# A change to a kernel

A Trainium2 kernel in raw Bass. Each change is traced through the code before it is run; then its result is given, and at the end why.

## The inputs

From the reference program:

~~~python
kernel_name = 'mk_conv_seq_d1_conv_nhwc512_08b3f2'
_drawn_inputs = setup_inputs
def setup_inputs(seed: int = 0):
    np.random.seed(seed)
    _w = jnp.asarray
    def _rec_inputs():
        import jax
        import jax.numpy as jnp
        _gk = jax.random.key(seed)
        x = 7.22e-05 + 1 * jax.random.normal(jax.random.fold_in(_gk, 1), (16, 32, 32, 512), jnp.float32)
        return x
    x = _rec_inputs()
    def _L0_conv_setup():
        import jax, jax.numpy as jnp
        import numpy as np
        CH = 512
        HEADS = 8
        HEAD_CH = 64
        HIDDEN = HEADS * HEAD_CH
        GROUPS = 32
        EPS = 1e-05
        def group_norm(x, scale, offset):
            b, h, w, c = x.shape
            xg = x.reshape(b, h, w, GROUPS, c // GROUPS)
            mean = jnp.mean(xg, axis=(1, 2, 4), keepdims=True)
            var = jnp.var(xg, axis=(1, 2, 4), keepdims=True)
            xg = (xg - mean) * jax.lax.rsqrt(var + EPS)
            return xg.reshape(b, h, w, c) * scale + offset
        key = jax.random.key(seed)
        ks = jax.random.split(key, 6)
        x = jax.random.normal(ks[0], (16, 32, 32, CH), dtype=jnp.float32)
        gn_scale = jnp.ones((CH,), dtype=jnp.float32)
        gn_offset = jnp.zeros((CH,), dtype=jnp.float32)
        w_qkv = jax.random.normal(ks[1], (CH, 3 * HIDDEN), dtype=jnp.float32) * 0.02
        w_out = jax.random.normal(ks[2], (HIDDEN, CH), dtype=jnp.float32) * 0.02
        b_out = jax.random.normal(ks[3], (CH,), dtype=jnp.float32) * 0.02
        return {'x': x, 'gn_scale': gn_scale, 'gn_offset': gn_offset, 'w_qkv': w_qkv, 'w_out': w_out, 'b_out': b_out}
    _L0_conv_all = _L0_conv_setup()
    _L0_conv_in = {k: v for k, v in _L0_conv_all.items() if k in ('gn_scale', 'gn_offset', 'w_qkv', 'w_out', 'b_out', )}
    del _L0_conv_all
    return {
        "x": x,
        "L0_conv_gn_scale": _L0_conv_in["gn_scale"],
        "L0_conv_gn_offset": _L0_conv_in["gn_offset"],
        "L0_conv_w_qkv": _L0_conv_in["w_qkv"],
        "L0_conv_w_out": _L0_conv_in["w_out"],
        "L0_conv_b_out": _L0_conv_in["b_out"],
    }
def setup_inputs(seed=0):
    import zlib
    import numpy as np
    out = dict(_drawn_inputs(seed))
    spreads = {'L0_conv_gn_scale': (1.0, 0.6), 'L0_conv_gn_offset': (0.0, 0.742)}
    factors = {'L0_conv_b_out': 3.014}
    for name, (base, spread) in spreads.items():
        noise = np.random.default_rng([zlib.crc32(name.encode()), seed]).standard_normal(out[name].shape)
        drawn = base * np.exp(spread * noise) if base else spread * noise
        out[name] = jnp.asarray(drawn.astype(out[name].dtype))
    for name, factor in factors.items():
        out[name] = (out[name] * factor).astype(out[name].dtype)
    return out
~~~

## The kernel

This version passes the check below. Parts that the changes do not touch are left out, as marked.

~~~python
import numpy as np
import concourse.bass as bass
from concourse import mybir
from contextlib import ExitStack
F32, F16, I32 = mybir.dt.float32, mybir.dt.float16, mybir.dt.int32
ACT = mybir.ActivationFunctionType
ALU = mybir.AluOpType
AX = mybir.AxisListType
P = 128
B, TOK, CH = 16, 1024, 512
HEADS, HD = 8, 64
GROUP = 16
EPS = 1e-5
CC = CH // P
TB = TOK // P
HALF = 512
VW = 130
LO = HD + 1
PV_COLS = 3 * (LO + HD) + LO
UNITS = 64
TOP = 2.0 ** 14
ROWC = 2.0 ** 15
PLACED = 6 * 16
SHIFT_UP = 8 * float(np.log(2.0))
EXPONENT = 0x7F800000
RSQRT_GUESS = float(0x5F3759DF)
NEWTON = 3
PIECES = 2 * CC
NORMED_MAX = float(GROUP * TOK) ** 0.5
Q_SCALE, K_SCALE, V_SCALE = 3, 4, 5
DVE_STEPS = 7
TOPS_PER_W = [3, 2, 3, 2, 3, 2, 2, 1]
def head_slot(pair, hh):
    return (pair % 2) * 2 + hh
def rows_of(hh):
    return slice(hh * HD, hh * HD + HD)
def v_slot(head):
    return head + 4 if head < 4 else head - 4
def head_tops(pair, hh):
    maxima = [("max", pair, hh, qb, kh) for qb in range(TB) for kh in range(2)]
    return maxima[:10] + [("shift", pair, hh, 0)] + maxima[10:] + [("shift", pair, hh, 1)]
def top_uses(step, u, last=False):
    w, hh = u % 8, u // 8
    if last and step == 3 and hh == 1:
        return []
    done = sum(TOPS_PER_W[:w])
    return head_tops(*((step, 1) if hh == 0 else ((step + 1) % 4, 0)))[done:done + TOPS_PER_W[w]]
TOPS_SINCE_SHIFT = (7, sum(TOPS_PER_W[:4]))
SIDE = [
    {0: "qk", 1: ("ot", 2, 0), 2: "qk", 3: ("ot", 2, 1), 4: "qk", 5: "qk", 6: ("ot", 3, 0),
     7: ("ot", 3, 1), 8: "out", 10: "out", 12: "out", 13: "out", 14: "out", 15: "out"},
    {0: "qk", 1: "xt", 2: "qk", 3: "xt", 4: "qk", 5: "xt", 6: "qk", 7: "xt", 8: "xt", 9: "xt", 10: "xt",
     11: "xt", 13: "out", 14: "out"},
    {0: ("ot", 0, 0), 1: ("ot", 0, 1), 2: "mean", 3: "qk", 4: "var", 5: "qk", 6: "qk", 7: "qk", 12: "v",
     13: "v", 14: "v"},
    {0: "qk", 1: ("ot", 1, 0), 2: "qk", 3: ("ot", 1, 1), 4: "qk", 5: "qk", 8: "v", 10: "v", 12: "v",
     13: "v", 14: "v"},
]
TOPS_AHEAD = [[1, 0], [0, 0]]
TOP_PLACES = [[(1, 2, 3), (2, 2, 3)], [(0, 1, 3), (1, 1, 3)]]
PLACE_AT = 10
SPLIT = ("qk", "v", "out")
def side_uses(step, u, first=False, last=False):
    kind = SIDE[step].get(u)
    if kind is None:
        return []
    if kind[0] == "ot":
        return [] if first and step == 0 else [kind]
    n = sum(k == kind for at, k in SIDE[step].items() if at < u)
    if kind == "qk":
        return [] if last and step == 3 else [("qk", (step + 1) % 4, "qk"[n % 2], n // 2)]
    if kind == "out":
        return [] if first else [("out", n + (list(SIDE[0].values()).count("out") if step == 1 else 0))]
    if last:
        return []
    if kind == "v":
        n += list(SIDE[2].values()).count("v") if step == 3 else 0
    return [(kind, n)]
def side_before(step, u, first=False, last=False):
    if u > 0:
        return side_uses(step, u - 1, first, last)
    return side_uses(step - 1, 15, first, last) if step > 0 else []
def follows_split(step, u, first=False, last=False):
    return any(use[0] in SPLIT for use in side_before(step, u, first, last))
def image_of(use, b, step):
    if use[0] in ("xt", "mean", "var", "v") or (use[0] == "qk" and step == 3):
        return b + 1
    if use[0] == "out" or (use[0] == "ot" and step == 0):
        return b - 1
    return b
def image_before(use, b, step, u):
    return image_of(use, b, step if u > 0 else step - 1)
SIDE_PROLOGUE = ([("xt", t) for t in range(TB)] + [("mean", 0), ("var", 0)]
                 + [("qk", 0, "qk"[i % 2], i // 2) for i in range(4)] + [("v", t) for t in range(TB)])
PROLOGUE = (SIDE_PROLOGUE[:-TB]
            + [use for t in range(TB) for use in [("v", t)] + head_tops(0, 0)[9 * t // 4:9 * (t + 1) // 4]])
EPILOGUE = [("ot", pair, half) for pair in (2, 3) for half in (0, 1)] + [("out", t) for t in range(TB)]
IMAGE_USES = [x for s in range(4) for u in range(16) for x in side_uses(s, u)]
HI_PARTS = ("qk", "v", "ot")
class Count:
    PER_IMAGE = {"side": len(IMAGE_USES), "hi": sum(x[0] in HI_PARTS for x in IMAGE_USES),
                 "top": HEADS * 18, "shifts": 2 * HEADS}
    def __init__(self, side=0, hi=0, top=0, shifts=0, mark=None):
        self.side, self.hi, self.top, self.shifts, self.top_bank = side, hi, top, shifts, 0
        self.mark = dict(mark or {"qk": 0, "v": 0, "ot": 0})
    def passed(self, use):
        if use[0] in ("max", "shift"):
            self.top = self.top + 1
            self.top_bank = 1 - self.top_bank
            if use[0] == "shift":
                self.shifts = self.shifts + 1
            return
        self.side = self.side + 1
        self.hi = self.hi + (use[0] in HI_PARTS)
        if use[0] in self.mark:
            self.mark[use[0]] = self.side
    def later(self, images):
        n = {name: images * per for name, per in self.PER_IMAGE.items()}
        then = Count(self.side + n["side"], self.hi + n["hi"], self.top + n["top"], self.shifts + n["shifts"],
                     {kind: at + n["side"] for kind, at in self.mark.items()})
        then.top_bank = self.top_bank
        return then
def wait(eng, sem, count):
    if not isinstance(count, int) or count > 0:
        eng.wait_ge(sem, count)
def conv_attention(nc, x, gamma, beta, w_qkv, w_out, b_out, out):
    x_blocks = x.rearrange("b h w c -> (b h w) c").rearrange("(n p) c -> n p c", p=P)
    out_blocks = out.rearrange("b h w c -> (b h w) c").rearrange("(n p) c -> n p c", p=P)
    ctx = ExitStack()
    with ctx:
        def sb(name, shape, dt):
            return ctx.enter_context(nc.sbuf_tensor(name, shape, dt))
        def ps(name, shape, dt):
            return ctx.enter_context(nc.psum_tensor(name, shape, dt))
        def sem(name):
            return ctx.enter_context(nc.semaphore(name))
        ident32 = sb("ident32", [P, P], F32)
        ident16 = sb("ident16", [P, P], F16)
        group_mean = sb("group_mean", [P, P], F32)
        gam = sb("gam", [P, CC], F32)
        bet = sb("bet", [P, CC], F32)
        bias = sb("bias", [P, CH], F32)
# ... lines 143 to 155 left out
        work = sb("work", [P, 6 * TOK], F32)
# ... lines 157 to 173 left out
        V = sb("V", [P, TB, 12, VW], F16)
        mx = sb("mx", [P, 2, TB, 2], F32)
        mx8 = sb("mx8", [P, TB], F32)
        ms = sb("ms", [P, 2, TB], F16)
        P32 = sb("P32", [P, 2, 2 * HALF], F32)
        Ph = sb("Ph", [P, 4, 2 * HALF], F16)
        Pl = sb("Pl", [P, 4, 2 * HALF], F16)
        pv_sum = sb("pv_sum", [P, 2, 4, LO + HD], F32)
        den = sb("den", [P, 2, 4], F32)
        O32 = sb("O32", [P, 2, TB, P], F32)
        OT = sb("OT", [P, 2, CC, TOK], F16)
        res = sb("res", [P, 4, CH], F32)
# ... lines 186 to 190 left out
        ST = ps("ST", [P, 2, 2 * HALF], F32)
        PV = ps("PV", [P, 512], F32)
        SD = ps("SD", [P, 512], F32)
        TP = ps("TP", [P, 2, 512], F32)
# ... lines 195 to 208 left out
        side_filled = sem("side_filled")
# ... lines 210 to 224 left out
        xn_lo = sem("xn_lo")
        v_moved = sem("v_moved")
        mx8_ready = sem("mx8_ready")
        shift_ready = sem("shift_ready")
        scores_ready = sem("scores_ready")
        exp_done = sem("exp_done")
        lo_dve = sem("lo_dve")
        lo_pool = sem("lo_pool")
        pv_done = sem("pv_done")
        pv_out = sem("pv_out")
        den_ready = sem("den_ready")
        o_normed = sem("o_normed")
        def wait_placed(eng, pairs):
            for hh in range(2):
                wait(eng, placed[hh], PLACED * pairs)
        block = ctx.enter_context(nc.Block())
        @block.sync
        def _(sp):
            sp.dma_start(w_stage, w_qkv.rearrange("(c p) n -> p c n", p=P)).then_inc(w_loaded, 16)
            sp.dma_start(wo_stage, w_out.rearrange("(c p) n -> p c n", p=P)).then_inc(w_loaded, 16)
            sp.dma_start(gam[:], gamma.rearrange("(c p) -> p c", p=P), allow_slow_non_contiguous=True).then_inc(w_loaded, 16)
            sp.dma_start(bet[:], beta.rearrange("(c p) -> p c", p=P), allow_slow_non_contiguous=True).then_inc(w_loaded, 16)
            sp.dma_start(bias[:], b_out.rearrange("(o c) -> o c", o=1).to_broadcast([P, CH])
                         ).then_inc(w_loaded, 16)
            def load_x(image, t, filled):
                src = x_blocks[bass.ds(sp.snap(image * TB + t), 1)].rearrange("o p c -> p (o c)")
                wait(sp, side_filled, filled)
                sp.dma_start(x_in[:, t % 2, :], src).then_inc(x_loaded[t % 2], 16)
            def load_res(image, t):
                src = x_blocks[bass.ds(sp.snap(image * TB + t), 1)].rearrange("o p c -> p (o c)")
                wait(sp, stored[t % 4], 32 * image + 16 * (t // 4))
                sp.dma_start(res[:, t % 4, :], src).then_inc(res_loaded[t % 4], 16)
            def store(image, t, drained):
                dst = out_blocks[bass.ds(sp.snap(image * TB + t), 1)].rearrange("o p c -> p (o c)")
                wait(sp, side_drained, drained)
                sp.dma_start(dst, res[:, t % 4, :]).then_inc(stored[t % 4], 16)
            def place(pair, cnt):
                sp.wait_ge(side_drained, cnt.mark["qk"])
                for hh in range(2):
                    r, other, slot = rows_of(hh), rows_of(1 - hh), head_slot(pair, hh)
                    q_hi, k_hi = QK_hi[r, pair % 2, 0, :], QK_hi[r, pair % 2, 1, :]
                    for dst, src in ((Q1[r, slot, :], q_hi), (K1[r, slot, :], k_hi),
                                     (Q1[other, slot, :], q_hi), (K1[other, slot, :], QK_lo[r, 1, :]),
                                     (Q2[r, slot, :], QK_lo[r, 0, :]), (K2[r, slot, :], k_hi)):
                        sp.dma_start(dst, src).then_inc(placed[hh], 16)
            def step(b, s, cnt, first=False, last=False):
                filled = []
                if s == 2:
                    for t in range(4):
                        load_res(b, t)
                for u in range(16):
                    for use in side_uses(s, u, first, last):
                        cnt.passed(use)
                        if use[0] == "xt":
                            filled.append(cnt.side)
                            if use[1] < TB - 2:
                                load_x(b + 1, use[1] + 2, filled[use[1]])
                        if use[0] == "out":
                            store(b - 1, use[1], cnt.side)
                            if use[1] < 4:
                                load_res(b - 1, use[1] + 4)
                    if s == 0 and u == 9 and not last:
                        load_x(b + 1, 0, cnt.side)
                        load_x(b + 1, 1, cnt.side)
                    if u == PLACE_AT and not (last and s == 3):
                        place((s + 1) % 4, cnt)
            cnt = Count()
            for use in SIDE_PROLOGUE:
                cnt.passed(use)
                if use[0] == "xt":
                    load_x(0, use[1], use[1] - 1)
                if use == ("qk", 0, "k", 1):
                    place(0, cnt)
            step(0, 0, cnt, first=True)
            step(0, 1, cnt, first=True)
            with nc.Fori(0, B - 2, engines=[sp.engine], hint_back_edge=True) as b:
                now = cnt.later(b)
                step(b, 2, now)
                step(b, 3, now)
                step(b + 1, 0, now)
                step(b + 1, 1, now)
            now = cnt.later(B - 2)
            step(B - 2, 2, now)
            step(B - 2, 3, now)
            for s in range(4):
                step(B - 1, s, now, last=True)
            for use in EPILOGUE:
                now.passed(use)
                if use[0] == "out":
                    store(B - 1, use[1], now.side)
                    if use[1] < 4:
                        load_res(B - 1, use[1] + 4)
            for t in range(4):
                sp.wait_ge(stored[t], 32 * B)
        @block.gpsimd
        def _(pool):
            nc.gpsimd.memset(ident32[:], 0.0).then_inc(const_ready, 1)
            nc.gpsimd.memset(group_mean[:], 1.0 / GROUP).then_inc(const_ready, 1)
            pool.wait_ge(const_ready, 2)
            nc.gpsimd.affine_select(out=ident32[:], in_=ident32[:], compare_op=ALU.not_equal, fill=1.0, base=0,
                                    pattern=[[-1, P]], channel_multiplier=1).then_inc(const_ready, 1)
            grouped = group_mean[:].rearrange("p (g c) -> p g c", c=GROUP)
            nc.gpsimd.affine_select(out=grouped, in_=grouped, compare_op=ALU.is_ge, fill=0.0, base=0,
                                    pattern=[[-GROUP, P // GROUP], [0, GROUP]], channel_multiplier=1
                                    ).then_inc(const_ready, 1)
            pool.wait_ge(const_ready, 4)
            nc.gpsimd.affine_select(out=grouped, in_=grouped, compare_op=ALU.is_ge, fill=0.0, base=GROUP - 1,
# ... lines 332 to 334 left out
            nc.gpsimd.partition_all_reduce(top[:, 0:3], red[:, 0:3], P, bass.bass_isa.ReduceOp.max
                                           ).then_inc(maxima_out, 1)
            pool.wait_ge(setup_done, 1)
            def newton(image):
                n = 4 * NEWTON * image
                pool.wait_ge(guess_ready, image + 1)
                for i in range(0, 4 * NEWTON, 4):
                    nc.gpsimd.tensor_tensor(nt[:, 0, :], root, root, ALU.mult).then_inc(newton_step, 1)
                    pool.wait_ge(newton_step, n + i + 1)
                    nc.gpsimd.tensor_tensor(nt[:, 1, :], nt[:, 0, :], half_v, ALU.mult).then_inc(newton_step, 1)
                    pool.wait_ge(newton_step, n + i + 2)
                    nc.gpsimd.tensor_tensor(nt[:, 0, :], three_halves, nt[:, 1, :], ALU.subtract
                                            ).then_inc(newton_step, 1)
                    pool.wait_ge(newton_step, n + i + 3)
                    nc.gpsimd.tensor_tensor(root, root, nt[:, 0, :], ALU.mult).then_inc(newton_step, 1)
                    pool.wait_ge(newton_step, n + i + 4)
            def low_xn(image, i):
                c, tokens = i % CC, bass.ts(i // CC, HALF)
                pool.wait_ge(xn_hi, PIECES * image + i + 1)
                nc.gpsimd.tensor_tensor(xn[:, 1, c, tokens], xT[:, c, tokens], xn[:, 0, c, tokens],
                                        ALU.subtract).then_inc(xn_lo, 1)
            def add_bias(image, t):
                pool.wait_ge(res_loaded[t % 4], 32 * image + 16 * (t // 4) + 16)
                nc.gpsimd.tensor_tensor(res[:, t % 4, :], res[:, t % 4, :], bias[:], ALU.add
                                        ).then_inc(res_biased, 1)
            def low_probs(b, v):
                pool.wait_ge(exp_done, UNITS * b + v + 1)
                wait(pool, pv_done, UNITS * b + v - 3)
                nc.gpsimd.tensor_tensor(Pl[:, v % 4, :], P32[:, v % 2, :], Ph[:, v % 4, :], ALU.subtract
                                        ).then_inc(lo_pool, 1)
            def normalise(b, half):
                pool.wait_ge(den_ready, 16 * b + half + 1)
                pair, hh, q = half // 4 % 4, half // 2 % 2, half % 2
                nc.gpsimd.tensor_tensor(O32[:, pair % 2, 4 * q:4 * q + 4, rows_of(hh)],
                                        pv_sum[:, half % 2, :, 0:HD],
                                        den[:, half % 2, :].unsqueeze(2).to_broadcast([P, 4, HD]), ALU.mult
                                        ).then_inc(o_normed, 1)
            LATE_BIAS = {(0, 12): 4, (0, 14): 5, (0, 15): 6, (1, 2): 7}
            def step(b, s, first=False, last=False):
                for u in range(16):
                    v = 16 * s + u
                    if v % 2 == 0 and not (first and v == 0):
                        low_probs(b, v - 1)
                    if v % 4 == 1 and not (first and v == 1):
                        normalise(b, v // 4 - 1)
                    if s == 2 and u == 5 and not last:
                        newton(b + 1)
                    if s == 2 and 8 <= u and not last:
                        low_xn(b + 1, u - 8)
                    if s == 3 and u < 4:
                        add_bias(b, u)
                    if (s, u) in LATE_BIAS and not first:
                        add_bias(b - 1, LATE_BIAS[s, u])
            newton(0)
            for i in range(PIECES):
                low_xn(0, i)
            step(0, 0, first=True)
            step(0, 1, first=True)
            with nc.Fori(0, B - 2, engines=[pool.engine], hint_back_edge=True) as b:
                step(b, 2)
                step(b, 3)
                step(b + 1, 0)
                step(b + 1, 1)
            step(B - 2, 2)
            step(B - 2, 3)
            for s in range(4):
                step(B - 1, s, last=True)
            low_probs(B - 1, UNITS - 1)
            normalise(B - 1, 15)
            for t in range(4, 8):
                add_bias(B - 1, t)
        @block.scalar
        def _(act):
            def side(use, image, cnt):
                if use[0] in HI_PARTS or use[0] == "xt":
                    act.wait_ge(side_filled, cnt.side + 1)
                if use[0] == "qk":
                    _, pair, which, half = use
                    wait_placed(act, 4 * image + pair - 1)
                    i, col = (0, Q_SCALE) if which == "q" else (1, K_SCALE)
                    nc.scalar.activation(QK_hi[:, pair % 2, i, bass.ts(half, HALF)], SD[:], ACT.Identity,
                                         scale=sc[:, col:col + 1]).then_inc(side_hi, 1)
                if use[0] == "v":
                    wait(act, v_moved, image)
                    nc.scalar.activation(V[:, use[1], 4:12, 0:HD],
                                         SD[:].rearrange("p (h d) -> p h d", d=HD), ACT.Identity,
                                         scale=sc[:, V_SCALE:V_SCALE + 1]).then_inc(side_hi, 1)
                if use[0] == "xt":
                    wait(act, xn_lo, PIECES * image)
                    wait(act, xn_hi, PIECES * image)
                    nc.scalar.activation(xT[:, :, bass.ts(use[1], P)], SD[:].rearrange("p (c n) -> p c n", c=CC),
                                         ACT.Copy).then_inc(side_drained, 1)
                if use[0] == "ot":
                    _, pair, half = use
                    nc.scalar.activation(OT[:, 0, pair, bass.ts(half, HALF)], SD[:], ACT.Copy
                                         ).then_inc(side_hi, 1)
                cnt.passed(use)
            def silu_parts(image, i):
                c, tokens = i % CC, bass.ts(i // CC, HALF)
                act.wait_ge(coef_ready, image + 1)
                wait(act, xn_f32, PIECES * image + i - 1)
                nc.scalar.activation(z[:, i % 2], xT[:, c, tokens], ACT.Identity, scale=az[:, c:c + 1],
                                     bias=bz[:, c:c + 1])
                nc.scalar.activation(th[:, i % 2], xT[:, c, tokens], ACT.Tanh, scale=ah[:, c:c + 1],
                                     bias=bh[:, c:c + 1]).then_inc(silu_ready, 1)
            def exponentials(b, v):
                act.wait_ge(scores_ready, UNITS * b + v + 1)
                if v % 2 == 0:
                    wait(act, lo_dve, 32 * b + v // 2)
                else:
                    wait(act, lo_pool, 32 * b + v // 2)
                nc.scalar.activation(P32[:, v % 2, :], ST[:, v % 2, :], ACT.Exp, scale=cns[:, 0:1])
                wait(act, pv_done, UNITS * b + v - 3)
                nc.scalar.activation(Ph[:, v % 4, :], ST[:, v % 2, :], ACT.Exp, scale=cns[:, 0:1]
                                     ).then_inc(exp_done, 1)
            def sums_out(b, half):
                act.wait_ge(pv_done, UNITS * b + 4 * half + 4)
                wait(act, o_normed, 16 * b + half - 1)
                nc.scalar.activation(pv_sum[:, half % 2].rearrange("p q c -> p (q c)")[:, 0:PV_COLS],
                                     PV[:, 0:PV_COLS], ACT.Copy).then_inc(pv_out, 1)
            def step(b, s, cnt, first=False, last=False):
                for u in range(16):
                    v = 16 * s + u
                    for use in side_before(s, u, first, last):
                        side(use, image_before(use, b, s, u), cnt)
                    exponentials(b, v)
                    if v % 4 == 1 and not (first and v == 1):
                        sums_out(b, v // 4 - 1)
                    if s == 2 and 7 <= u < 15 and not last:
                        silu_parts(b + 1, u - 7)
            cnt = Count()
            for use in PROLOGUE[:TB]:
                side(use, 0, cnt)
            act.wait_ge(wq_ready, 1)
            nc.scalar.activation(w_abs, wq[:, 0], ACT.Abs).then_inc(w_abs_ready, 1)
            act.wait_ge(setup_done, 1)
            for use in SIDE_PROLOGUE[TB:]:
                side(use, 0, cnt)
                if use[0] == "var":
                    for i in range(PIECES):
                        silu_parts(0, i)
# ... lines 476 to 488 left out
            sums_out(B - 1, 15)
            for use in EPILOGUE:
                side(use, B - 1, now)
        @block.vector
        def _(dve):
            steps = [0]
            def then(ins):
                steps[0] += 1
                ins.then_inc(setup_step, 1)
                dve.wait_ge(setup_step, steps[0])
            def scale_of(dst, inverse, size):
                n = size.shape[1]
                then(nc.vector.tensor_scalar(size, size, 1e-30, None, ALU.max))
                then(nc.vector.tensor_scalar(pw[:, 0:n].bitcast(I32), size.bitcast(I32), EXPONENT, None,
                                             ALU.bitwise_and))
                then(nc.vector.tensor_scalar(inverse, pw[:, 0:n], 1.0 / TOP, None, ALU.mult))
                then(nc.vector.reciprocal(dst, inverse))
            def side(use, image, cnt):
                kind = use[0]
                if kind == "xt":
                    cnt.passed(use)
                    return
                dve.wait_ge(side_filled, cnt.side + 1)
                if kind in HI_PARTS:
                    dve.wait_ge(side_hi, cnt.hi + 1)
                if kind == "qk":
                    _, pair, which, half = use
                    cols = bass.ts(half, HALF)
                    wait_placed(dve, 4 * image + pair)
                    i, col = (0, Q_SCALE) if which == "q" else (1, K_SCALE)
                    nc.vector.scalar_tensor_tensor(out=QK_lo[:, i, cols], in0=SD[:], scalar=sc[:, col:col + 1],
                                                   in1=QK_hi[:, pair % 2, i, cols], op0=ALU.mult,
                                                   op1=ALU.subtract).then_inc(side_drained, 1)
                if kind == "v":
                    wait(dve, v_moved, image)
                    nc.vector.scalar_tensor_tensor(
                        out=V[:, use[1], 4:12, LO:LO + HD], in0=SD[:].rearrange("p (h d) -> p h d", d=HD),
                        scalar=sc[:, V_SCALE:V_SCALE + 1], in1=V[:, use[1], 4:12, 0:HD],
                        op0=ALU.mult, op1=ALU.subtract).then_inc(side_drained, 1)
                if kind == "ot":
                    _, pair, half = use
                    cols = bass.ts(half, HALF)
                    nc.vector.tensor_tensor(OT[:, 1, pair, cols], SD[:], OT[:, 0, pair, cols],
                                            ALU.subtract).then_inc(side_drained, 1)
                if kind == "out":
                    dve.wait_ge(res_biased, TB * image + use[1] + 1)
                    nc.vector.scalar_tensor_tensor(out=res[:, use[1] % 4, :], in0=SD[:],
                                                   scalar=cns[:, 1:2], in1=res[:, use[1] % 4, :],
                                                   op0=ALU.mult, op1=ALU.add).then_inc(side_drained, 1)
                if kind == "mean":
                    n = DVE_STEPS * image
                    nc.vector.tensor_copy(gmean, SD[:, 0:CC]).then_inc(side_drained, 1)
# ... lines 541 to 545 left out
                    nc.vector.tensor_tensor(vd, dev2, mv[:, :, 1], ALU.add).then_inc(dev_ready, 1)
                if kind == "var":
                    n = DVE_STEPS * image + 2
                    nc.vector.tensor_scalar(veps, SD[:, 0:CC], EPS, None, ALU.add
# ... lines 550 to 558 left out
            def shifts(hh, half, cnt):
                blocks = slice(4 * half, 4 * half + 4)
                dve.wait_ge(top_drained, cnt.top)
                nc.vector.tensor_reduce(mx8[:, blocks], mx[:, hh, blocks], AX.X, ALU.max).then_inc(mx8_ready, 1)
                dve.wait_ge(mx8_ready, cnt.shifts + 1)
                nc.vector.tensor_scalar(ms[:, hh, blocks], mx8[:, blocks], cns[:, 3:4], -1.0 / (HD * ROWC),
                                        ALU.subtract, ALU.mult).then_inc(shift_ready, 1)
            def top_use(use, cnt):
                dve.wait_ge(top_filled, cnt.top + 1)
                if use[0] == "max":
                    _, pair, hh, qb, kh = use
                    nc.vector.reduce_max(mx[:, hh, qb, kh:kh + 1], TP[:, cnt.top_bank], AX.X
                                         ).then_inc(top_drained, 1)
                else:
                    _, pair, hh, half = use
                    r = rows_of(1 - hh)
                    nc.vector.tensor_copy(Q2[r, head_slot(pair, hh), bass.ts(half, HALF)], TP[r, cnt.top_bank]
                                          ).then_inc(top_drained, 1)
                cnt.passed(use)
                if use[0] == "max" and use[3:] in ((3, 1), (7, 1)):
                    shifts(use[2], use[3] // 4, cnt)
            def channel_stats(image, i, cnt):
                dve.wait_ge(side_drained, cnt.side)
                c, half = i // 2, i % 2
                stats = nc.vector.bn_stats(st[:, c, 6 * half:6 * half + 6], xT[:, c, bass.ts(half, HALF)])
                if i == 7:
                    stats.then_inc(bn_done, 1)
            def aggregate(image):
                for c in range(CC):
                    aggr = nc.vector.bn_aggr(mv[:, c, :], st[:, c, :])
                aggr.then_inc(chan_stats, 1)
                dve.wait_ge(chan_stats, image + 1)
            def coefficients(image):
                n = DVE_STEPS * image + 3
                dve.wait_ge(newton_step, 4 * NEWTON * (image + 1))
                nc.vector.tensor_tensor(a_c, gam[:], root, ALU.mult).then_inc(dve_step, 1)
                dve.wait_ge(dve_step, n + 1)
                nc.vector.tensor_tensor(ma_c, gmean, a_c, ALU.mult).then_inc(dve_step, 1)
                dve.wait_ge(dve_step, n + 2)
                nc.vector.tensor_tensor(b_c, bet[:], ma_c, ALU.subtract).then_inc(dve_step, 1)
                dve.wait_ge(dve_step, n + 3)
                nc.vector.tensor_scalar(ah, a_c, 0.5, None, ALU.mult)
                nc.vector.tensor_scalar(bh, b_c, 0.5, None, ALU.mult).then_inc(dve_step, 1)
                dve.wait_ge(dve_step, n + 4)
                nc.vector.tensor_scalar(az, ah, sc[:, 2:3], None, ALU.mult)
                nc.vector.tensor_scalar(bz, bh, sc[:, 2:3], None, ALU.mult).then_inc(coef_ready, 1)
            def silu(image, i):
                c, tokens = i % CC, bass.ts(i // CC, HALF)
                dve.wait_ge(silu_ready, PIECES * image + i + 1)
                nc.vector.scalar_tensor_tensor(out=xT[:, c, tokens], in0=th[:, i % 2], scalar=1.0, in1=z[:, i % 2],
                                               op0=ALU.add, op1=ALU.mult).then_inc(xn_f32, 1)
                dve.wait_ge(xn_f32, PIECES * image + i + 1)
                nc.vector.tensor_copy(xn[:, 0, c, tokens], xT[:, c, tokens]).then_inc(xn_hi, 1)
            def low_probs(b, v):
                dve.wait_ge(exp_done, UNITS * b + v + 1)
                wait(dve, pv_done, UNITS * b + v - 3)
                nc.vector.tensor_tensor(Pl[:, v % 4, :], P32[:, v % 2, :], Ph[:, v % 4, :], ALU.subtract
                                        ).then_inc(lo_dve, 1)
            def sums(b, half):
                dve.wait_ge(pv_out, 16 * b + half + 1)
                nc.vector.reciprocal(den[:, half % 2, :], pv_sum[:, half % 2, :, HD])
                nc.vector.tensor_tensor(pv_sum[:, half % 2, 0:3, 0:HD], pv_sum[:, half % 2, 0:3, 0:HD],
                                        pv_sum[:, half % 2, 0:3, LO:LO + HD], ALU.add).then_inc(den_ready, 1)
            def move_v(b, cnt):
                wait(dve, pv_done, UNITS * b)
                dve.wait_ge(side_drained, cnt.side)
                nc.vector.tensor_copy(V[:, :, 0:4, :], V[:, :, 8:12, :]).then_inc(v_moved, 1)
            def step(b, s, cnt, first=False, last=False):
                for u in range(16):
                    v = 16 * s + u
                    for use in side_before(s, u, first, last):
                        side(use, image_before(use, b, s, u), cnt)
                    tops = top_uses(s, u, last)
                    late = follows_split(s, u, first, last)
                    ahead = TOPS_AHEAD[u % 8 == 7][late]
                    for use in tops[:ahead]:
                        top_use(use, cnt)
                    if v % 2 == 1:
                        low_probs(b, v - 1)
                    for use in tops[ahead:]:
                        top_use(use, cnt)
                    if v % 4 == 1 and not (first and v == 1):
                        sums(b, v // 4 - 1)
                    if s == 0 and u == 7:
                        move_v(b, cnt)
                    if s == 1 and u >= 12 and not last:
                        channel_stats(b + 1, 2 * u - 24, cnt)
                        channel_stats(b + 1, 2 * u - 23, cnt)
                    if s == 2 and not last:
                        if u == 1:
                            aggregate(b + 1)
                        if u == 6:
                            coefficients(b + 1)
                        if u >= 8:
                            silu(b + 1, u - 8)
            nc.vector.memset(K2[:], ROWC)
            nc.vector.memset(three_halves, 1.5)
            dve.wait_ge(const_ready, 5)
            nc.vector.tensor_copy(ident16[:], ident32[:])
            dve.wait_ge(w_loaded, 16 * 5)
            then(nc.vector.tensor_reduce(red[:, 0:1], w_stage, AX.XY, ALU.max, apply_absolute_value=True))
            then(nc.vector.tensor_reduce(red[:, 1:2], wo_stage, AX.XY, ALU.max, apply_absolute_value=True))
            then(nc.vector.scalar_tensor_tensor(out=absg[:], in0=gam[:], scalar=-1.0, in1=gam[:],
                                                op0=ALU.mult, op1=ALU.max))
            then(nc.vector.scalar_tensor_tensor(out=absb[:], in0=bet[:], scalar=-1.0, in1=bet[:],
                                                op0=ALU.mult, op1=ALU.max))
            then(nc.vector.scalar_tensor_tensor(out=bound[:], in0=absg[:], scalar=NORMED_MAX, in1=absb[:],
                                                op0=ALU.mult, op1=ALU.add))
            nc.vector.tensor_reduce(red[:, 2:3], bound[:], AX.X, ALU.max).then_inc(maxima_in, 1)
            dve.wait_ge(maxima_out, 1)
            scale_of(sc[:, 0:3], inv[:, 0:3], top[:, 0:3])
            nc.vector.tensor_scalar(bound16[:], bound[:], sc[:, 2:3], None, ALU.mult)
            nc.vector.tensor_scalar(wq[:, 0], w_stage, sc[:, 0:1], None, ALU.mult).then_inc(wq_ready, 1)
            dve.wait_ge(wq_ready, 1)
            then(nc.vector.scalar_tensor_tensor(out=wq[:, 1], in0=w_stage, scalar=sc[:, 0:1], in1=wq[:, 0],
                                                op0=ALU.mult, op1=ALU.subtract))
            then(nc.vector.tensor_scalar(wo[:, 0], wo_stage, sc[:, 1:2], None, ALU.mult))
            then(nc.vector.scalar_tensor_tensor(out=wo[:, 1], in0=wo_stage, scalar=sc[:, 1:2], in1=wo[:, 0],
                                                op0=ALU.mult, op1=ALU.subtract))
            nc.vector.memset(V[:, :, :, HD:LO], 1.0)
            nc.vector.memset(V[:, :, :, VW - 1:VW], 0.0)
            cnt = Count()
            for use in PROLOGUE[:TB]:
                side(use, 0, cnt)
            for i in range(8):
                channel_stats(0, i, cnt)
            dve.wait_ge(bn_done, 1)
            aggregate(0)
            dve.wait_ge(bound_out, 1)
            for i in range(3):
                then(nc.vector.tensor_reduce(top[:, 3 + i:4 + i], bound_psum[:, i, :], AX.X, ALU.max))
            scale_of(sc[:, 3:6], inv[:, 3:6], top[:, 3:6])
            then(nc.vector.tensor_scalar(tot[:, 0:3], inv[:, 3:6], inv[:, 0:1], inv[:, 2:3], ALU.mult, ALU.mult))
            then(nc.vector.tensor_scalar(cns[:, 0:1], tot[:, 0:1], tot[:, 1:2], HD ** -0.5, ALU.mult, ALU.mult))
            then(nc.vector.tensor_scalar(cns[:, 1:2], tot[:, 2:3], inv[:, 1:2], None, ALU.mult))
            then(nc.vector.reciprocal(cns[:, 2:3], cns[:, 0:1]))
            nc.vector.tensor_scalar(cns[:, 3:4], cns[:, 2:3], SHIFT_UP, None, ALU.mult).then_inc(setup_done, 1)
            dve.wait_ge(setup_done, 1)
            for use in PROLOGUE[TB:]:
                if use[0] in ("max", "shift"):
                    top_use(use, cnt)
                else:
                    side(use, 0, cnt)
                if use[0] == "var":
                    coefficients(0)
                    for i in range(PIECES):
# ... lines 705 to 718 left out
            sums(B - 1, 15)
            for use in EPILOGUE:
                side(use, B - 1, now)
        @block.tensor
        def _(pe):
            PASSES = [(c, i, j) for c in range(CC) for i, j in ((0, 0), (0, 1), (1, 0))]
            def three_passes(stationary, moving, part):
                for c, i, j in PASSES if part is None else PASSES[:6] if part == 0 else PASSES[6:]:
                    ins = nc.tensor.matmul(SD[:], stationary(i, c), moving(j, c),
                                           start=(c == 0 and i + j == 0), stop=(c == CC - 1 and i == 1))
                return ins
            def top_use(use, cnt):
                bank = cnt.top_bank
                wait(pe, top_drained, cnt.top - 1)
                if use[0] == "max":
                    _, pair, hh, qb, kh = use
                    r = rows_of(hh)
                    if qb == kh == 0:
                        wait(pe, side_drained, cnt.mark["qk"])
                    ins = nc.tensor.matmul(TP[:, bank], QK_hi[r, pair % 2, 0, bass.ts(qb, P)],
                                           QK_hi[r, pair % 2, 1, bass.ts(kh, HALF)],
                                           start=True, stop=True)
                else:
                    _, pair, hh, half = use
                    pe.wait_ge(shift_ready, cnt.shifts + 1)
# ... lines 744 to 749 left out
            def side(use, image, cnt, part=None):
                kind = use[0]
                if part != 1:
                    wait(pe, side_drained, cnt.side)
                if kind in ("qk", "v") and part != 1:
                    half = use[3] if kind == "qk" else use[1] // 4
                    pe.wait_ge(xn_lo, PIECES * image + CC * (half + 1))
                if kind == "qk":
                    _, pair, which, half = use
                    col = pair * P + (0 if which == "q" else CH)
                    ins = three_passes(lambda i, c: wq[:, i, c, col:col + P],
                                       lambda j, c: xn[:, j, c, bass.ts(half, HALF)], part)
# ... lines 762 to 764 left out
                if kind == "out":
                    if part != 1:
                        pe.wait_ge(side_drained, cnt.mark["ot"])
                    ins = three_passes(lambda i, c: OT[:, i, c, bass.ts(use[1], P)],
                                       lambda j, c: wo[:, j, c, :], part)
                if part == 0:
                    return
                if kind == "ot":
                    _, pair, half = use
                    pe.wait_ge(o_normed, 16 * image + 4 * (pair + 1))
                    for i in range(4):
                        ins = nc.tensor.transpose(SD[:, bass.ts(i, P)], O32[:, pair % 2, 4 * half + i, :],
                                                  ident32[:])
                if kind == "xt":
                    t = use[1]
                    pe.wait_ge(x_loaded[t % 2], 16 * (TB // 2 * image + t // 2 + 1))
                    for c in range(CC):
                        ins = nc.tensor.transpose(SD[:, bass.ts(c, P)], x_in[:, t % 2, bass.ts(c, P)],
                                                  ident32[:])
                if kind == "mean":
                    pe.wait_ge(chan_stats, image + 1)
                    ins = nc.tensor.matmul(SD[:, 0:CC], group_mean[:], mv[:, :, 0], start=True, stop=True)
                if kind == "var":
                    pe.wait_ge(dev_ready, image + 1)
                    ins = nc.tensor.matmul(SD[:, 0:CC], group_mean[:], vd, start=True, stop=True)
# ... lines 790 to 807 left out
            def times_v(b, v, i, cnt):
                head, kp = v // 8, v % 4
                if i == 0:
                    pe.wait_ge(exp_done, UNITS * b + v + 1)
                    if v % 2 == 0:
                        pe.wait_ge(lo_dve, 32 * b + v // 2 + 1)
                    else:
                        pe.wait_ge(lo_pool, 32 * b + v // 2 + 1)
                    if kp == 0:
# ... lines 817 to 822 left out
                for qb in range(4):
# ... lines 824 to 831 left out
                    for n, (cols, stationary, moving) in enumerate(products):
                        ins = nc.tensor.matmul(PV[:, cols], stationary, moving, start=kb == qb == n == 0,
                                               stop=kb == TB - 1, skip_group_check=True)
                if i == 1:
                    ins.then_inc(pv_done, 1)
            def step(b, s, cnt, first=False, last=False):
                for u in range(16):
                    v = 16 * s + u
                    sides, tops = side_uses(s, u, first, last), top_uses(s, u, last)
                    before = (b, v - 2) if v >= 2 else (b - 1, UNITS + v - 2)
                    scores(b, v, 0, cnt)
                    scores(b, v, 1, cnt)
                    late = follows_split(s, u, first, last)
                    place = TOP_PLACES[u % 8 == 7][late]
                    for use in tops[:place[0]]:
                        top_use(use, cnt)
                    if not (first and v < 2):
                        times_v(*before, 0, cnt)
                        times_v(*before, 1, cnt)
                    for use in tops[place[0]:place[1]]:
                        top_use(use, cnt)
                    for use in sides:
                        if use[0] in SPLIT:
                            side(use, image_of(use, b, s), cnt, part=0)
                    for use in tops[place[1]:place[2]]:
                        top_use(use, cnt)
                    for use in sides:
                        side(use, image_of(use, b, s), cnt, part=1 if use[0] in SPLIT else None)
                    for use in tops[place[2]:]:
                        top_use(use, cnt)
            cnt = Count()
            pe.wait_ge(const_ready, 5)
            for use in PROLOGUE[:TB]:
                side(use, 0, cnt)
            pe.wait_ge(w_abs_ready, 1)
# ... lines 867 to 872 left out
            pe.wait_ge(setup_done, 1)
            for use in PROLOGUE[TB:]:
                if use[0] in ("max", "shift"):
                    top_use(use, cnt)
                else:
                    side(use, 0, cnt)
            step(0, 0, cnt, first=True)
# ... lines 880 to 891 left out
            for v in (UNITS - 2, UNITS - 1):
                times_v(B - 1, v, 0, now)
                times_v(B - 1, v, 1, now)
            for use in EPILOGUE:
                side(use, B - 1, now)
_INS = ["x", "L0_conv_gn_scale", "L0_conv_gn_offset", "L0_conv_w_qkv", "L0_conv_w_out", "L0_conv_b_out"]
def kernel(**inputs):
    import concourse.bacc as bacc
    from concourse.bass_utils import run_bass_kernel_spmd as run
    nc = bacc.Bacc("TRN2", target_bir_lowering=False, num_devices=1)
    arrays, args = {}, []
    for name in _INS:
        a = np.ascontiguousarray(inputs[name])
        arrays[f"in_{name}"] = a
        args.append(nc.dram_tensor(f"in_{name}", a.shape, mybir.dt.from_np(a.dtype), kind="ExternalInput").ap())
    args.append(nc.dram_tensor("out_0", (B, 32, 32, CH), F32, kind="ExternalOutput").ap())
    conv_attention(nc, *args)
    return run(nc, [arrays], core_ids=[0]).results[0]["out_0"]
~~~

## The check

Each version is built for the chip and then run in the instruction-level simulator with its race detector on. The run must end, and the outputs must be finite and agree with the reference within bounds. A version can fail by a data race, a semaphore race, a deadlock, NaN or inf, wrong values, a read of memory that it has not written, or a refusal by the build. The simulator fills memory that was never written with NaN and refuses most reads of bytes that still belong to an earlier tile.

## Change 1, to the kernel above

~~~diff
--- before.py
+++ after.py
@@ -47,13 +47,13 @@
     return head_tops(*((step, 1) if hh == 0 else ((step + 1) % 4, 0)))[done:done + TOPS_PER_W[w]]
 TOPS_SINCE_SHIFT = (7, sum(TOPS_PER_W[:4]))
 SIDE = [
-    {0: "qk", 1: ("ot", 2, 0), 2: "qk", 3: ("ot", 2, 1), 4: "qk", 5: "qk", 6: ("ot", 3, 0),
-     7: ("ot", 3, 1), 8: "out", 10: "out", 12: "out", 13: "out", 14: "out", 15: "out"},
-    {0: "qk", 1: "xt", 2: "qk", 3: "xt", 4: "qk", 5: "xt", 6: "qk", 7: "xt", 8: "xt", 9: "xt", 10: "xt",
-     11: "xt", 13: "out", 14: "out"},
-    {0: ("ot", 0, 0), 1: ("ot", 0, 1), 2: "mean", 3: "qk", 4: "var", 5: "qk", 6: "qk", 7: "qk", 12: "v",
-     13: "v", 14: "v"},
-    {0: "qk", 1: ("ot", 1, 0), 2: "qk", 3: ("ot", 1, 1), 4: "qk", 5: "qk", 8: "v", 10: "v", 12: "v",
+    {0: "qk", 2: "qk", 3: ("ot", 3, 0), 4: "qk", 5: ("ot", 3, 1), 6: "qk", 8: "out", 9: "xt", 10: "out", 11: "xt",
+     12: "out", 13: "xt", 14: "out", 15: "xt"},
+    {0: "qk", 1: "xt", 2: "qk", 3: "xt", 4: "qk", 5: "xt", 6: "qk", 7: "xt", 8: "out", 10: "out", 12: "out",
+     13: "mean", 14: "out", 15: "var"},
+    {0: "qk", 1: ("ot", 0, 0), 2: "qk", 3: ("ot", 0, 1), 4: "qk", 6: "qk", 7: ("ot", 1, 0), 9: ("ot", 1, 1),
+     12: "v", 14: "v"},
+    {0: "qk", 2: "qk", 3: ("ot", 2, 0), 4: "qk", 5: ("ot", 2, 1), 6: "qk", 8: "v", 9: "v", 10: "v", 12: "v",
      13: "v", 14: "v"},
 ]
 TOPS_AHEAD = [[1, 0], [0, 0]]
@@ -94,7 +94,7 @@
                  + [("qk", 0, "qk"[i % 2], i // 2) for i in range(4)] + [("v", t) for t in range(TB)])
 PROLOGUE = (SIDE_PROLOGUE[:-TB]
             + [use for t in range(TB) for use in [("v", t)] + head_tops(0, 0)[9 * t // 4:9 * (t + 1) // 4]])
-EPILOGUE = [("ot", pair, half) for pair in (2, 3) for half in (0, 1)] + [("out", t) for t in range(TB)]
+EPILOGUE = [("ot", 3, half) for half in (0, 1)] + [("out", t) for t in range(TB)]
 IMAGE_USES = [x for s in range(4) for u in range(16) for x in side_uses(s, u)]
 HI_PARTS = ("qk", "v", "ot")
 class Count:
@@ -283,7 +283,7 @@
                             store(b - 1, use[1], cnt.side)
                             if use[1] < 4:
                                 load_res(b - 1, use[1] + 4)
-                    if s == 0 and u == 9 and not last:
+                    if s == 0 and u == 6 and not last:
                         load_x(b + 1, 0, cnt.side)
                         load_x(b + 1, 1, cnt.side)
                     if u == PLACE_AT and not (last and s == 3):
@@ -377,7 +377,7 @@
                         low_probs(b, v - 1)
                     if v % 4 == 1 and not (first and v == 1):
                         normalise(b, v // 4 - 1)
-                    if s == 2 and u == 5 and not last:
+                    if s == 2 and u == 1 and not last:
                         newton(b + 1)
                     if s == 2 and 8 <= u and not last:
                         low_xn(b + 1, u - 8)
@@ -641,13 +641,13 @@
                         sums(b, v // 4 - 1)
                     if s == 0 and u == 7:
                         move_v(b, cnt)
-                    if s == 1 and u >= 12 and not last:
-                        channel_stats(b + 1, 2 * u - 24, cnt)
-                        channel_stats(b + 1, 2 * u - 23, cnt)
+                    if s == 1 and 8 <= u < 12 and not last:
+                        channel_stats(b + 1, 2 * u - 16, cnt)
+                        channel_stats(b + 1, 2 * u - 15, cnt)
+                    if s == 1 and u == 12 and not last:
+                        aggregate(b + 1)
                     if s == 2 and not last:
-                        if u == 1:
-                            aggregate(b + 1)
-                        if u == 6:
+                        if u == 4:
                             coefficients(b + 1)
                         if u >= 8:
                             silu(b + 1, u - 8)
~~~

### Trace

1. The hunks in order.
 - `SIDE`: moves the SD-bank uses. The eight "xt" are split, four in step 0 (u=9,11,13,15) and four in step 1 (u=1,3,5,7). "mean"/"var" go to step 1 u=13,15. The "ot" of pair p is issued later, with pairs 0 and 1 in step 2, pair 2 in step 3 and pair 3 in the next step 0. "out" is 4+4 and "v" is 2+6. Touches SD, `xT`, `x_in`, `OT`, `O32`, `side_*`, `x_loaded`.
 - `EPILOGUE`: drops pair 2.
 - SP: the loads of x tiles 0 and 1 move from u=9 to u=6.
 - Pool: `newton` moves from step 2 u=5 to u=1.
 - DVE: `channel_stats` moves to step 1 u=8..11, `aggregate` to u=12, `coefficients` to step 2 u=4.

2. Do the index counts still yield every tile once? `n = sum(k == kind for at, k in SIDE[step].items() if at < u)` counts within one step only.
 - "out": step 0 gives 0..3; step 1 adds `list(SIDE[0].values()).count("out")` = 4, giving 4..7. Correct.
 - "v": step 2 gives 0,1; step 3 adds 2, giving 2..7. Correct.
 - "qk": four per step at `n % 2`, `n // 2`. Correct.
 - "xt": it falls to `return [(kind, n)]` with no addition. Step 0 yields t=0,1,2,3 and step 1 yields t=0,1,2,3 again. Tiles 4..7 never occur outside the prologue. Followed in steps 3 to 5.

3. SP with image 1 (b=0, `first=True`). At step 0 u=6 it issues loads 0 and 1. Each xt of t<6 runs `load_x(b + 1, use[1] + 2, filled[use[1]])`, so step 0 issues loads 2,3,4,5. Could step 1 fail while building, by a short `filled`? `filled = []` is fresh, but t restarts at 0, so `filled[0..3]` exist. Step 1 then issues loads 2,3,4,5 a second time. There is no exception, and ten loads per image instead of eight.

4. The even slot, `x_in[:, 0, :]`, and `x_loaded[0]`. The prologue loads 0,2,4,6 leave 64. For image 1, load 0 brings 80, load 2 brings 96, load 4 brings 112. PE waits `16 * (TB // 2 * image + t // 2 + 1)`.
 - Step 0 xt0: wait 80, met by load 0. Step 0 xt2: wait 96, met by load 2. Load 4 is issued once xt2 has been filled.
 - Step 1 u=1, second xt0: wait 80 again. The semaphore already stands at 96 or more, so the wait says nothing about load 4.
 - The transposes then read `x_in[:, 0, ...]` while load 4 writes it.

5. Does anything else order load 4 before that read? The printed waits on `x_loaded` are only the PE one. SP issues load 4 and goes on; `wait(sp, side_filled, filled)` concerns the earlier reads, not the DMA's completion. The Trainium skill's DMA page states that the ordering available is the full completion increment; here that is 112, which no wait asks for before the read. The odd slot is the same: load 5 against the second xt1. Load 2 of step 1 is also held only by the second xt0's `side_filled`, so loads 4 and 2 both write slot 0 with no order between them. These are real conflicts; elapsed time between u=13 and the next u=1 may often hide the stale bytes but orders nothing.

6. Later consequences. `xT` token blocks 4..7 for image 1 keep image 0's activated values, and blocks 0..3 are rewritten from tiles 4 and 5, then 2 and 3, as whichever loads landed. The values would be finite but wrong. `x_loaded[0]` ends image 1 at 64+5·16 = 144, while image 2's xt0 waits 16·(8+1) = 144: leftover increments meet that wait. This is a semaphore fault as well, but a later one.

7. Does an earlier fault exist in step 0? "ot" of pair 3 at step 0 uses image b-1 by `image_of` and is dropped when `first`. ACT's xt write to `xT` waits `xn_lo` and `xn_hi` at 8 for image 1, so image 0's pieces are finished. Loads 0 and 1 at u=6 follow the prologue's transposes through `side_filled`. Whether `x_in` shares bytes with another name is on left-out lines.

8. `O32` reuse with the later "ot". Pair 0 is read at step 2 u=1,3. Half 8 overwrites that parity through `den_ready`, `pv_out` and `pv_done` 36, and the PE product for v=35 is issued at step 2 u=5. The Trainium skill's TensorE page says matmuls complete in program order, so that increment follows the transposes. Pair 1 is read at u=7,9 against half 12 in step 3. Pair 3, read at step 0 u=3,5, meets half 4 in step 1. Ordered.

9. Supply of "ot": pair 1 needs half 7, normalised at v=33 (step 2 u=1), before u=7. Pair 2 needs half 11, normalised at v=49 (step 3 u=1), before u=3. Pair 3 needs half 15, at the next u=1. No circular wait appears.

10. `OT` reuse: the last "out" is step 1 u=14 and the new image's first "ot" is step 2 u=1; ACT's write waits `side_filled` beyond it. `EPILOGUE` now lacks only pair 3, since pair 2 runs in step 3 of the last image. Counts come from `IMAGE_USES`, so they stay common to all engines.

11. Statistics: `aggregate` at step 1 u=12 follows `bn_stats` of u=11 on DVE without a `bn_done` wait. Between them lie three `top_use` calls, the third fill held by PE's `wait(pe, top_drained, cnt.top - 1)`, so a drain after the `bn_stats` has been observed. The DVE queue is strict FIFO by the skill, though that alone is no visibility fence. This place comes after step 5's conflict in any case. "mean" at u=13 waits `chan_stats`, "var" waits `dev_ready`, `newton` waits `guess_ready`, `coefficients` waits `newton_step`. No cycle.

12. Ranking. The unordered load 4 against the second xt0's read in step 1 of the first image is met first and exists on every schedule. The stale-count semaphore at image 2 and the wrong values follow it. The forecast is a data race on `x_in`, with wrong values as what would remain if the detector missed it.

Verdict before the run: it fails with a data race (chance of passing: 2 in 100).

### Result

The version failed with a data race.

~~~text
RaceCondition: Single-core race (core 0)
READ(work) without proper synchronization with prior op WRITE(work) that updates x_loaded0 to 112, but this READ only waited on x_loaded0 >= 96. The prior op is SDMA packets on HWDGE queue of SP (qSPDynamicHW) engines 0,1,2,3,4,5,6,7,8,9,10,11,12,13,14,15 (#41 on engine 0).
Prior Instruction I-106 :  SP DMACopy wait:S[side_filled]>=29 out=[dt.float32@work_set+4096:[[6144, 128], [1, 512]]] in=[dt.float32@in_x_set+786432:[[512, 128], [1, 512]]] queue=qSPDynamicHW mode=Copy oob_is_err=True cce_op=AluOpType.bypass single_packet=False ant_dge_precooked=True  update:S[x_loaded0]+=16
Current Instruction I-7007 :  PE Matmult wait:S[x_loaded0]>=80 out=[dt.float32@SD_set:[[512, 128], [1, 128]]] in=[dt.float32@ident32_set:[[128, 128], [1, 128]], dt.float32@work_set+4096:[[6144, 128], [1, 128]]] start_tensor_calc=True stop_tensor_calc=True is_transpose=True tile_size=(128, 128) tile_position=(0, 0) 
~~~

## Trying a fix

Steps 2 to 5 found this fault: I-106 is load 4, bringing `x_loaded0` to 112, and I-7007 is the second xt0, waiting for 80; the message credits 96. Step 1 must number tiles 4 to 7, and `load_x` must not index the per-step `filled`.

~~~diff
--- before.py
+++ after.py
@@ -76,4 +76,6 @@
     if kind == "v":
         n += list(SIDE[2].values()).count("v") if step == 3 else 0
+    if kind == "xt" and step == 1:
+        n += list(SIDE[0].values()).count("xt")
     return [(kind, n)]
 def side_before(step, u, first=False, last=False):
@@ -269,5 +271,4 @@
                         sp.dma_start(dst, src).then_inc(placed[hh], 16)
             def step(b, s, cnt, first=False, last=False):
-                filled = []
                 if s == 2:
                     for t in range(4):
@@ -277,7 +278,6 @@
                         cnt.passed(use)
                         if use[0] == "xt":
-                            filled.append(cnt.side)
                             if use[1] < TB - 2:
-                                load_x(b + 1, use[1] + 2, filled[use[1]])
+                                load_x(b + 1, use[1] + 2, cnt.side)
                         if use[0] == "out":
                             store(b - 1, use[1], cnt.side)
~~~

Xt4 waits for 112, and loads 6 and 7 wait for xt4 and xt5, so each image makes eight loads and each slot alternates write and read. `cnt.side` equals the entry that `filled` held. The remaining risk is a fault that the race hid: `aggregate` closely behind `bn_stats`, the later "ot" uses, or left-out waits. The printed top and side handshakes appear to order the first two, so passing is likely. Chance of passing: 83 in 100.

The patched version passed the check.

The pass confirms that eight distinct tiles per image, each awaited by its own count, remove the race in the simulator; the patched version was not run on a chip. The patch cures the fault, adds no order beyond each load's own, and gives up no part of the change. The `cnt.side` hunk was not tested alone. The forecast's "left-out waits" stayed a named risk, and the printed lines show no other place to mend.

## Why change 1 failed

The deciding rule is in the Trainium skill's DMA page: only the full completion count shows that data landed, so each read must be ordered after the count that its own load brings. The original kernel kept all eight "xt" in `SIDE[1]`, where `n` ran 0..7 and every wait named its own load.

A chip would be harmed too: the read can be stale, and token blocks 4..7 of `xT` never receive image 1's input tiles.

The trace in hindsight. The forecast before the run was right, and steps 2 to 5 decided it.

Step 1's "The "ot" of pair p is issued later" is false for pairs 1, 2 and 3. Pair 1 moves from step 3 to step 2, pair 2 from the next step 0 to step 3, pair 3 from step 0 u=6,7 to u=3,5.

Step 10's "`EPILOGUE` now lacks only pair 3" is false: its "ot" uses are pair 3 only; pair 2 was dropped.

Step 6's stale 144 recounts correctly. The patched version lacks it: four loads per slot leave 128.

Step 7's doubt is settled only in part: the message shows that `x_in` lies in `work`, but what else is placed there is on left-out lines. Step 11's "No cycle" rested partly on left-out lines. The simulator pass clears `aggregate`'s new place there, not on a chip.

To carry over. When a schedule change splits one kind of use over two steps, recount the index that numbers it across both steps, and check that each buffer read is ordered, by its own wait or through another's, after the count its own load brings. Check also any per-step list that those indices look up.
